# A change to a kernel

A Trainium2 kernel in raw Bass. Each change is traced through the code before it is run; then its result is given, and at the end why.

## The inputs

The reference program's inputs, by name, type and shape:

~~~text
x: float32 [1, 2048, 256]
ctx_1024: float32 [1, 1601, 256]
L0_attn_w_qkv: float32 [768, 256]
L0_attn_w_out: float32 [256, 256]
L0_attn_b_out: float32 [256]
L0_xattn_w_cq: float32 [256]
L0_xattn_b_cq: float32 []
L0_xattn_w_c: float32 [256]
L0_xattn_b_c: float32 []
L0_xattn_w_q: float32 [256]
L0_xattn_b_q: float32 []
L0_xattn_W_l: float32 [256, 1024]
L0_xattn_b_l: float32 [256]
L0_ffn_Wm: float32 [256, 256]
L0_ffn_bm: float32 [256]
L0_ffn_expert_emb: float32 [32, 16]
L0_ffn_W1: float32 [16, 32, 128]
L0_ffn_b1: float32 [16, 128]
L0_ffn_W2: float32 [16, 128, 32]
L0_ffn_b2: float32 [16, 32]
L0_ffn_Wo: float32 [256, 256]
L0_ffn_bo: float32 [256]
~~~

## The kernel

This version passes the check below. Parts that the changes do not touch are left out, as marked.

~~~python
from contextlib import ExitStack
import concourse.bass as bass
from concourse import mybir
F32 = mybir.dt.float32
F32R = mybir.dt.float32r
BF16 = mybir.dt.bfloat16
ALU = mybir.AluOpType
ACT = mybir.ActivationFunctionType
AX = mybir.AxisListType
P = 128
T = 2048
D = 256
KD = D // P
NB = T // P
CH = 512
NC = T // CH
BPC = CH // P
LN_EPS = 1e-5
NH, HD = 16, 16
HG = 4
NG = NH // HG
VW = HD + 1
SCALE = HD ** -0.5
Q_PART = [0, 1, 2, 0, 1, 0]
K_PART = [0, 0, 0, 1, 1, 2]
KROWS = HD * len(Q_PART)
MROWS = KROWS + 3
L = 1601
LB = (L + P - 1) // P
LLAST = L - (LB - 1) * P
# ... lines 31 to 37 left out
def tokens(c):
    return slice(c * CH, (c + 1) * CH)
def at(i, n=1):
    return bass.ds(i, n)
# ... lines 42 to 47 left out
class Chain:
    def __init__(self, eng, sem, base=0):
        self.eng, self.sem, self.base, self.n = eng, sem, base, 0
    def then(self, instruction):
        instruction.then_inc(self.sem, 1)
        self.n += 1
    def wait(self):
        self.eng.wait_ge(self.sem, self.base + self.n)
    def link(self, instruction):
        self.then(instruction)
        self.wait()
class Phase:
# ... lines 60 to 66 left out
    def sb(self, name, shape, dt=F32):
        return self.stack.enter_context(self.nc.sbuf_tensor(f"{self.name}_{name}", shape, dt))
    def ps(self, name, shape, dt=F32):
        return self.stack.enter_context(self.nc.psum_tensor(f"{self.name}_{name}", shape, dt))
    def sem(self, name):
        return self.stack.enter_context(self.nc.semaphore(f"{self.name}_{name}"))
class LayerNorm:
    def __init__(self, ph, name):
        self.stats, self.mv = ph.sb(name + "_stats", [P, NB, 6]), ph.sb(name + "_mv", [P, NB, 2])
        self.var, self.std, self.rstd = (ph.sb(f"{name}_{n}", [P, NB]) for n in ("var", "std", "rstd"))
        self.stats_done, self.mv_done, self.var_ready, self.std_ready, self.rstd_ready, self.done = (
            ph.sem(f"{name}_{n}") for n in ("stats_done", "mv_done", "var_ready", "std_ready", "rstd_ready", "done"))
    def collect(self, dve, x, c):
        blocks = range(c * BPC, (c + 1) * BPC)
# ... lines 81 to 85 left out
        dve.wait_ge(self.mv_done, (c + 1) * BPC)
        at_c = slice(c * BPC, (c + 1) * BPC)
        dve.tensor_scalar(self.var[:, at_c], self.mv[:, at_c, 1], LN_EPS, None, ALU.add).then_inc(self.var_ready, 1)
    def root(self, act, c):
        at_c = slice(c * BPC, (c + 1) * BPC)
        act.wait_ge(self.var_ready, c + 1)
        act.activation(self.std[:, at_c], self.var[:, at_c], ACT.Sqrt).then_inc(self.std_ready, 1)
    def apply(self, dve, x, out, c):
        at_c = slice(c * BPC, (c + 1) * BPC)
# ... lines 95 to 97 left out
        for b in range(c * BPC, (c + 1) * BPC):
            dve.tensor_scalar(out[:, b, :], x[:, b, :], self.mv[:, b, 0:1], self.rstd[:, b:b + 1],
                              ALU.subtract, ALU.mult).then_inc(self.done, 1)
class Turn:
    def __init__(self, ph, name, banks, ident):
        self.banks, self.ident = banks, ident
        self.turned, self.high_done, self.low_done = (
            ph.sem(f"{name}_{n}") for n in ("turned", "high_done", "low_done"))
    def turn(self, pe, src, c, k, ready=None):
        n = c * KD + k
        if ready is not None:
            pe.wait_ge(ready, (c + 1) * BPC)
        if n >= 2:
            pe.wait_ge(self.low_done, n - 1)
        for j in range(BPC):
            last = pe.transpose(self.banks[n % 2][:, j * P:(j + 1) * P], src[:, c * BPC + j, k * P:(k + 1) * P],
                                self.ident[:, :])
        last.then_inc(self.turned, 1)
    def high(self, act, hi, c, k, plain=None):
        n = c * KD + k
        act.wait_ge(self.turned, n + 1)
        if plain is not None:
            act.activation(plain, self.banks[n % 2], ACT.Copy)
        act.activation(hi, self.banks[n % 2], ACT.Copy).then_inc(self.high_done, 1)
    def low(self, dve, hi, lo, c, k):
        n = c * KD + k
        dve.wait_ge(self.high_done, n + 1)
        dve.tensor_tensor(lo, self.banks[n % 2], hi, ALU.subtract).then_inc(self.low_done, 1)
def phase_qkv(nc, io, keep):
    with Phase(nc, "qkv") as ph:
# ... lines 128 to 131 left out
        xh, xl = ph.sb("xh", [P, KD, T], F32R), ph.sb("xl", [P, KD, T], F32R)
        parts = ph.sb("parts", [P, 3, 3, CH], BF16)
        rem = ph.sb("rem", [P, 3, CH])
        banks = ph.ps("banks", [P, 8, CH])
        ln = LayerNorm(ph, "ln")
        turn = Turn(ph, "turn", (banks[:, 0, :], banks[:, 1, :]), ident)
        w_in, wh_done, w_split, qk_ready, p1_ready, r1_ready, p2_ready, p3_ready, v_ready, v_out, v_out_act = map(ph.sem, (
            "w_in", "wh_done", "w_split", "qk_ready", "p1_ready", "r1_ready", "p2_ready", "p3_ready", "v_ready", "v_out", "v_out_act"))
        x_in = [ph.sem(f"x_in{c}") for c in range(NC)]
        stored = [ph.sem(f"stored{n}") for n in range(3)]
# ... lines 142 to 146 left out
        def _(sp):
            for c in range(NC):
                sp.dma_start(x[:, c * BPC:(c + 1) * BPC, :],
                             io["x"][tokens(c), :].rearrange("(b p) d -> p b d", p=P)).then_inc(x_in[c], 16)
            for n in range(NQ):
                ft, c = n % FT, n // FT
                sp.wait_ge(p3_ready, n + 1)
                sp.dma_start(io["qk_parts"][ft // KD, :, at((ft % KD) * P, P), tokens(c)].rearrange("a p t -> p a t"),
# ... lines 155 to 158 left out
        def _(pool):
# ... lines 160 to 164 left out
            pool.tensor_tensor(wl[:, :, :], w[:, :, :], wh[:, :, :], ALU.subtract).then_inc(w_split, 1)
        @block.vector
        def _(dve):
# ... lines 168 to 171 left out
            def triple(n):
                dve.wait_ge(p1_ready, n + 1)
                dve.tensor_tensor(rem[:, n % 3, :], banks[:, QB + n % 3, :], parts[:, n % 3, 0, :], ALU.subtract)\
                    .then_inc(r1_ready, 1)
            def finish(n):
                dve.wait_ge(p2_ready, n + 1)
                dve.tensor_tensor(parts[:, n % 3, 2, :], rem[:, n % 3, :], parts[:, n % 3, 1, :], ALU.subtract)\
                    .then_inc(p3_ready, 1)
            def low(c):
                for k in range(KD):
                    turn.low(dve, xh[:, k, tokens(c)], xl[:, k, tokens(c)], c, k)
# ... lines 183 to 199 left out
        def _(act):
            def first(n):
# ... lines 202 to 208 left out
            def high(c):
                for k in range(KD):
                    turn.high(act, xh[:, k, tokens(c)], c, k)
# ... lines 212 to 214 left out
            for c in range(NC):
                for n in range(c * FT, (c + 1) * FT):
                    first(n)
# ... lines 218 to 226 left out
                act.activation(keep["v"][:, b, :], banks[:, VB + b % 3, 0:D], ACT.Copy).then_inc(v_out_act, 1)
        @block.tensor
        def _(pe):
            def turn_chunk(c):
                for k in range(KD):
                    turn.turn(pe, x, c, k, ready=ln.done)
            pe.wait_ge(w_in, 32)
            turn_chunk(0)
            pe.wait_ge(w_split, 1)
            for c in range(NC):
                pe.wait_ge(turn.low_done, (c + 1) * KD)
                for n in range(c * FT, (c + 1) * FT):
                    if n >= 3:
                        pe.wait_ge(r1_ready, n - 2)
                    feat = slice((n % FT) * P, (n % FT + 1) * P)
                    split_product(pe, banks[:, QB + n % 3, :],
                                  [(wh[:, k, feat], wl[:, k, feat], xh[:, k, tokens(c)], xl[:, k, tokens(c)])
                                   for k in range(KD)]).then_inc(qk_ready, 1)
                if c + 1 < NC:
                    turn_chunk(c + 1)
            for b in range(NB):
                if b >= 3:
                    pe.wait_ge(v_out if (b - 3) % 2 else v_out_act, (b - 3) // 2 + 1)
                tok, feat = slice(b * P, (b + 1) * P), slice(2 * D, 3 * D)
                split_product(pe, banks[:, VB + b % 3, 0:D],
                              [(xh[:, k, tok], xl[:, k, tok], wh[:, k, feat], wl[:, k, feat]) for k in range(KD)]).then_inc(v_ready, 1)
def causal_steps():
    return [(qc, kb, max(kb - BPC * qc, 0) * P) for qc in range(NC) for kb in range(BPC * (qc + 1))]
# ... lines 255 to 279 stand in the diff
        vg = ph.sb("vg", [P, NB, HG, 32])
        prob = ph.sb("prob", [P, 3, HG, CH])
# ... lines 282 to 332 stand in the diff
                pool.dma_start(dst[:, :], io[name]).then_inc(constb_in, 16)
            pool.memset(kst[KROWS:MROWS, :], 1.0).then_inc(ones_ready, 1)
        @block.tensor
        def _(pe):
            def max_tile(r, u, bank):
                qb, c, width, h = tiles[u]
                out = banks[:, bank, 0:width]
                diagonal = c == qb // BPC
                last = pe.matmul(out, qst[0:KROWS, at(r * (HG * T) + h * T + qb * P, P)],
                                 kst[0:KROWS, at(r * (HG * T) + h * T + c * CH, width)], start=True, stop=not diagonal)
# ... lines 343 to 372 stand in the diff
                    out = banks[:, S + h, off:CH]
                    diagonal = kb >= BPC * qc
                    last = pe.matmul(out, kst[0:MROWS, at(g * (HG * T) + h * T + kb * P, P)],
                                     qst[0:MROWS, at(g * (HG * T) + h * T + qc * CH + off, CH - off)],
                                     start=True, stop=not diagonal)
                    if diagonal:
                        last = pe.matmul(out[:, 0:P], identb[:, :], mask_kq[:, :], start=False, stop=True)
                last.then_inc(s_ready, 1)
            def values(g, s):
                qc, kb, off = steps[s]
                if s == 0:
                    pe.wait_ge(vg_ready, g + 1)
                if kb == 0:
                    pe.wait_ge(o_copied, FREE + g * NC + qc)
                pe.wait_ge(exp_done, g * (2 * NS) + 2 * (s + 1))
                for h in range(HG):
# ... lines 389 to 401 stand in the diff
                    n = items(g, slots[1], n)
                    if s < NS:
                        scores(g, s, 1)
                    n = items(g, slots[2], n)
                    if s >= LAG:
                        values(g, s - LAG)
                    n = items(g, slots[3], n)
# ... lines 409 to 424 stand in the diff
                for s in range(NS):
                    g = fresh(act, loop, NG - 1)
                    qc, kb, off = steps[s]
                    act.wait_ge(pv_done, FREE + g * NS + max(s - 2, 0))
                    for pair in range(2):
                        act.wait_ge(s_ready, g * (2 * NS) + 2 * s + pair + 1)
                        heads = slice(2 * pair, 2 * pair + 2)
                        act.activation(prob[:, s % 3, heads, off:CH], banks[:, 2 * pair:2 * pair + 2, off:CH], ACT.Exp,
                                       scale=SCALE).then_inc(exp_done, 1)
                        if pair == 0 and s - 3 in last_step:
                            copy_output(g, last_step.index(s - 3))
                copy_output(g, NC - 1)
            def copy_output(g, qc):
                act.wait_ge(pv_done, FREE + g * NS + last_step[qc] + 1)
                act.activation(osb[:, qc % 2, :], banks[:, O, :], ACT.Copy).then_inc(o_copied, 1)
            act.sem_inc(o_copied, FREE)
            with act.Fori(0, NG) as g:
                round_(g)
        @block.vector
        def _(dve):
            def max_tile(r, u, bank):
# ... lines 446 to 463 stand in the diff
                                .rearrange("p b (h d) -> p b h d", h=HG)).then_inc(vg_ready, 1)
            def scale_output(g, qc, bank, n):
                dve.wait_ge(ring_read, FIRST + g * ITEMS + n)
                turned = banks[:, bank, :].rearrange("p (b h d) -> p b h d", b=BPC, h=HG)
                dve.reciprocal(rden[:, :, :], turned[:, :, :, HD]).then_inc(rden_ready, 1)
                dve.wait_ge(rden_ready, g * NC + qc + 1)
                return dve.tensor_tensor(keep["attn"][:, qc * BPC:(qc + 1) * BPC, at(g * (HG * HD), HG * HD)]
# ... lines 471 to 509 stand in the diff
        w, bias, ident = ph.sb("w", [P, KD, D]), ph.sb("bias", [P, D]), ph.sb("ident", [P, P])
        wh, wl = ph.sb("wh", [P, KD, D], F32R), ph.sb("wl", [P, KD, D], F32R)
        ah, al = ph.sb("ah", [P, KD, T], F32R), ph.sb("al", [P, KD, T], F32R)
        banks = ph.ps("banks", [P, 8, CH])
        ln = LayerNorm(ph, "ln")
        turn_a = Turn(ph, "a", (banks[:, 0, :], banks[:, 1, :]), ident)
        turn_c = Turn(ph, "c", (banks[:, 2, :], banks[:, 3, :]), ident)
        w_in, x_in, wh_done, w_split, xb_done, o_ready, o_added = map(ph.sem, (
            "w_in", "x_in", "wh_done", "w_split", "xb_done", "o_ready", "o_added"))
        block = ph.stack.enter_context(nc.Block())
        @block.sync
        def _(sp):
            sp.dma_start(ident[:, :], io["ident"]).then_inc(w_in, 16)
            sp.dma_start(w[:, :, :], io["woutT"].rearrange("(k p) f -> p k f", p=P)).then_inc(w_in, 16)
            sp.dma_start(bias[:, :], io["b_out"].partition_broadcast(P)).then_inc(x_in, 16)
            sp.dma_start(x1[:, :, :], io["x"].rearrange("(b p) d -> p b d", p=P)).then_inc(x_in, 16)
        @block.gpsimd
        def _(pool):
            pool.wait_ge(x_in, 32)
            for b in range(NB):
                pool.tensor_tensor(x1[:, b, :], x1[:, b, :], bias[:, :], ALU.add).then_inc(xb_done, 1)
        @block.vector
        def _(dve):
            dve.wait_ge(w_in, 32)
            dve.tensor_copy(wh[:, :, :], w[:, :, :]).then_inc(wh_done, 1)
            dve.wait_ge(wh_done, 1)
            dve.tensor_tensor(wl[:, :, :], w[:, :, :], wh[:, :, :], ALU.subtract).then_inc(w_split, 1)
            def low_a(c):
                for k in range(KD):
                    turn_a.low(dve, ah[:, k, tokens(c)], al[:, k, tokens(c)], c, k)
            def low_c(c):
                for k in range(KD):
                    turn_c.low(dve, ch[:, k, tokens(c)], cl[:, k, tokens(c)], c, k)
            low_a(0)
            low_a(1)
            for c in range(NC):
                for b in range(c * BPC, (c + 1) * BPC):
# ... lines 547 to 549 left out
                dve.wait_ge(o_added, (c + 1) * BPC)
# ... lines 551 to 558 left out
        def _(act):
            def high_a(c):
                for k in range(KD):
                    turn_a.high(act, ah[:, k, tokens(c)], c, k)
            def high_c(c):
                for k in range(KD):
                    turn_c.high(act, ch[:, k, tokens(c)], c, k, plain=cT[:, k, tokens(c)])
# ... lines 566 to 575 left out
        def _(pe):
            def turn_attention(c):
                for k in range(KD):
                    turn_a.turn(pe, keep["attn"], c, k)
            def turn_norm(c):
                for k in range(KD):
                    turn_c.turn(pe, cn, c, k, ready=ln.done)
            def project(c):
                pe.wait_ge(turn_a.low_done, (c + 1) * KD)
                for b in range(c * BPC, (c + 1) * BPC):
                    if b >= 2:
                        pe.wait_ge(o_added, b - 1)
                    tok = slice(b * P, (b + 1) * P)
# ... lines 589 to 601 left out
def phase_cross(nc, io, keep):
    cT = keep["cT"]
    with Phase(nc, "cross") as ph:
# ... lines 605 to 609 left out
        prob, total, rtotal = ph.sb("prob", [P, L]), ph.sb("total", [P, NB]), ph.sb("rtotal", [P, NB])
        pTh, pTl = ph.sb("pTh", [P, LB, P], F32R), ph.sb("pTl", [P, LB, P], F32R)
        banks = ph.ps("banks", [P, 8, CH])
# ... lines 613 to 615 left out
        rows = lambda t: P if t < LB - 1 else LLAST
        in_, q_in, split_s, split_done, cw_s, cw_ready, s_ready, nm_ready, exp_done, turned, high_done, low_done, \
            o_ready, r_ready, o_done, qT_split = map(ph.sem, (
                "in", "q_in", "split_s", "split_done", "cw_s", "cw_ready", "s_ready", "nm_ready", "exp_done", "turned",
# ... lines 620 to 630 left out
        def _(pool):
# ... lines 632 to 635 left out
            pool.tensor_tensor(ql[:, 0:LB - 1, :], q[:, 0:LB - 1, :], qh[:, 0:LB - 1, :], ALU.subtract).then_inc(split_done, 1)
            pool.tensor_tensor(ql[0:LLAST, LB - 1, :], q[0:LLAST, LB - 1, :], qh[0:LLAST, LB - 1, :],
                               ALU.subtract).then_inc(split_done, 1)
        @block.vector
        def _(dve):
            def weigh(i, first=False):
                for k in range(KD):
                    dve.tensor_scalar(cw[:, k, :], cT[:, k, at(i * P, P)], wcol[:, 0, k:k + 1], wcol[:, 1, k:k + 1],
# ... lines 644 to 647 left out
                dve.tensor_tensor(cwl[:, :, :], cw[:, :, :], cwh[:, :, :], ALU.subtract).then_inc(cw_ready, 1)
            def maximum(i):
                dve.wait_ge(s_ready, i + 1)
                dve.tensor_reduce(keep["nmax"][:, at(i)], banks[:, S:S + 4, :].rearrange("p b c -> p (b c)")[:, 0:L],
                                  AX.X, ALU.max, negate=True).then_inc(nm_ready, 1)
            def low(i):
                for g, ts in enumerate(GROUPS):
                    dve.wait_ge(high_done, i * NGR + g + 1)
                    r = rows(ts[-1])
                    dve.tensor_tensor(pTl[0:r, ts[0]:ts[-1] + 1, :], banks[0:r, R + g % 2, 0:len(ts) * P]
                                      .rearrange("p (t c) -> p t c", c=P), pTh[0:r, ts[0]:ts[-1] + 1, :],
                                      ALU.subtract).then_inc(low_done, 1)
            def normalise(i):
                dve.reciprocal(rtotal[:, at(i)], total[:, at(i)]).then_inc(r_ready, 1)
                dve.wait_ge(r_ready, i + 1)
                dve.wait_ge(o_ready, i + 1)
                dve.tensor_scalar(keep["c2q"][:, at(i), :].rearrange("p a d -> p (a d)"), banks[:, O, 0:D],
                                  rtotal[:, at(i)], None, ALU.mult).then_inc(o_done, 1)
# ... lines 666 to 670 left out
            dve.tensor_tensor(qTl[:, :, :], qT[:, :, :], qTh[:, :, :], ALU.subtract).then_inc(qT_split, 1)
# ... lines 672 to 684 left out
        def _(act):
            def exponent(i):
                act.wait_ge(nm_ready, i + 1)
                act.activation(prob[:, :], banks[:, S:S + 4, :].rearrange("p b c -> p (b c)")[:, 0:L], ACT.Exp,
                               bias=keep["nmax"][:, at(i)], accum_out=total[:, at(i)]).then_inc(exp_done, 1)
            def high(i):
                for g, ts in enumerate(GROUPS):
                    act.wait_ge(turned, i * NGR + g + 1)
                    r = rows(ts[-1])
# ... lines 694 to 701 left out
        def _(pe):
            CHUNKS = [(a, min(a + CH, LPAD)) for a in range(0, LPAD, CH)]
            def score(i, chunk, first=False):
                a, b = CHUNKS[chunk]
                if chunk == 0:
                    pe.wait_ge(cw_ready, i + 1)
                    if not first:
# ... lines 709 to 711 left out
                if chunk == len(CHUNKS) - 1:
                    last.then_inc(s_ready, 1)
            def turn(i, g, first=False):
# ... lines 715 to 718 left out
                for n, t in enumerate(GROUPS[g]):
                    last = pe.transpose(banks[0:rows(t), R + g % 2, n * P:(n + 1) * P], prob[:, t * P:t * P + rows(t)],
                                        ident[:, :])
                last.then_inc(turned, 1)
            def attend(i):
                pe.wait_ge(low_done, (i + 1) * NGR)
                pe.wait_ge(o_done, FREE + i)
                split_product(pe, banks[:, O, 0:D], [(pTh[0:rows(t), t, :], pTl[0:rows(t), t, :], qh[0:rows(t), t, :],
                                                      ql[0:rows(t), t, :]) for t in range(LB)]).then_inc(o_ready, 1)
# ... lines 728 to 745 left out
def phase_fuse(nc, io, keep):
    x1, cn, cT, ch, cl, c2q = (keep[n] for n in ("x1", "cn", "cT", "ch", "cl", "c2q"))
    with Phase(nc, "fuse") as ph:
# ... lines 749 to 763 left out
        in_, chain_s, w_split, xb_done, mul_done, mh_done, ml_done, z_ready, z_added, sm, sm_e, sm_pe, w_fused = map(ph.sem, (
# ... lines 765 to 783 left out
        def _(dve):
            chain = Chain(dve, chain_s)
            dve.wait_ge(in_, 128)
            for b in range(NB):
                if b:
                    chain.wait()
                chain.then(dve.tensor_tensor_reduce(junk[:, :], cn[:, b, :], wc[:, :], 1.0, 0.0, ALU.mult, ALU.add,
                                                    rowc[:, b:b + 1]))
            chain.wait()
            chain.link(dve.tensor_tensor(smax[:, :], rowc[:, :], keep["nmax"][:, :], ALU.subtract))
            for n in range(3):
                chain.link(dve.tensor_scalar(smax[:, :], smax[:, :], bs[:, n:n + 1], None, ALU.add))
            dve.tensor_reduce(one[:, 0:1], smax[:, :], AX.X, ALU.max).then_inc(sm, 1)
            low_parts = slice(KD, 3 * KD)
            chain.link(dve.tensor_copy(wh[:, low_parts, :], w[:, low_parts, :]))
            dve.tensor_tensor(wl[:, low_parts, :], w[:, low_parts, :], wh[:, low_parts, :], ALU.subtract).then_inc(w_split, 1)
            dve.wait_ge(sm_pe, 1)
            dve.tensor_reduce(one[0:1, 1:2], banks[0:1, SM, 0:P], AX.X, ALU.max, negate=True).then_inc(sm, 1)
# ... lines 802 to 812 left out
            chain.wait()
            chain.link(dve.tensor_copy(wh[:, 0:KD, :], w[:, 0:KD, :]))
            dve.tensor_tensor(wl[:, 0:KD, :], w[:, 0:KD, :], wh[:, 0:KD, :], ALU.subtract).then_inc(w_fused, 1)
            def low_q(c):
                for k in range(KD):
# ... lines 818 to 821 left out
                    dve.tensor_tensor(mul[:, k, :], turn_q.banks[n % 2], cT[:, k, tokens(c)], ALU.mult).then_inc(mul_done, 1)
                    turn_q.low(dve, qTh[:, c % 2, k, :], qTl[:, c % 2, k, :], c, k)
                for k in range(KD):
                    dve.wait_ge(mh_done, c * KD + k + 1)
                    dve.tensor_tensor(ml[:, c % 2, k, :], mul[:, k, :], mh[:, c % 2, k, :], ALU.subtract).then_inc(ml_done, 1)
# ... lines 827 to 830 left out
            for c in range(NC):
# ... lines 832 to 837 left out
                dve.wait_ge(z_added, (c + 1) * BPC)
# ... lines 839 to 844 left out
        def _(act):
            act.wait_ge(sm, 3)
            act.activation(e[:, :], smax[:, :], ACT.Exp, bias=one[:, 2:3], accum_out=one[:, 3:4]).then_inc(sm_e, 1)
            def high_q(c):
                for k in range(KD):
                    if c >= 2:
                        act.wait_ge(z_ready, (c - 1) * BPC)
# ... lines 852 to 867 left out
        def _(pe):
# ... lines 869 to 889 left out
            def fuse(c):
# ... lines 891 to 895 left out
                for b in range(c * BPC, (c + 1) * BPC):
                    if b >= 2:
                        pe.wait_ge(z_added, b - 1)
                    tok, own = slice(b * P, (b + 1) * P), slice((b % BPC) * P, (b % BPC + 1) * P)
# ... lines 900 to 913 left out
def phase_route(nc, io, keep):
    nh, nl, stack, wT = (keep[n] for n in ("nh", "nl", "stack", "wT"))
    with Phase(nc, "route") as ph:
        ident, identb = ph.sb("ident", [P, P]), ph.sb("identb", [P, P], BF16)
# ... lines 918 to 927 left out
        X, GB, TB = 0, 2, 4
        in_, chain_s, w_split, h_ready, th_done, tl_done, stacked0, stacked1, g_ready, shifted, expd, w1_done, rem_done, \
            w2_done, w3_done, turned, copied, identb_in = map(ph.sem, (
# ... lines 931 to 951 left out
        def _(pool):
            pool.dma_start(identb[:, :], io["ident"]).then_inc(identb_in, 16)
        @block.vector
        def _(dve):
            chain = Chain(dve, chain_s)
# ... lines 957 to 959 left out
            dve.tensor_tensor(wl[:, :, :], w[:, :, :], wh[:, :, :], ALU.subtract).then_inc(w_split, 1)
            dve.tensor_tensor(gl[:, :], gw[:, :], gh[:, :], ALU.subtract).then_inc(w_split, 1)
# ... lines 962 to 970 left out
            def pair(n):
                dve.wait_ge(th_done, n + 1)
                dve.scalar_tensor_tensor(out=tl[:, n % 2, :], in0=banks[:, X + n % 2, :], scalar=bcol[:, n % KD:n % KD + 1],
                                         in1=th[:, n % 2, :], op0=ALU.add, op1=ALU.subtract).then_inc(tl_done, 1)
            for c in range(NC):
# ... lines 976 to 980 left out
                dve.tensor_tensor(row["shifted"][:, :, :], gates, spread(col["max"]), ALU.subtract).then_inc(shifted, 1)
                dve.wait_ge(expd, c + 1)
                chain.link(dve.tensor_reduce(col["sum"][:, :], row["expd"][:, :, :], AX.X, ALU.add))
# ... lines 984 to 989 left out
                chain.link(dve.tensor_tensor(row["first"][:, :, :], row["first"][:, :, :], row["second"][:, :, :], ALU.add))
                if c >= 1:
                    dve.wait_ge(rem_done, c)
                dve.tensor_tensor(row["wgt"][:, :, :], row["first"][:, :, :], row["prob"][:, :, :], ALU.mult).then_inc(w1_done, 1)
                dve.wait_ge(w2_done, 2 * c + 1)
                wide = lambda n: row[n][:, :, :].rearrange("p (b q h) e -> p b q (h e)", b=BPC, q=FH // 2)
                dve.tensor_tensor(wide("rem"), wide("wgt"), parts[:, :, :, 0, :], ALU.subtract).then_inc(rem_done, 1)
                dve.wait_ge(w2_done, 2 * c + 2)
                dve.tensor_tensor(parts[:, :, :, 2, :], wide("rem"), parts[:, :, :, 1, :], ALU.subtract).then_inc(w3_done, 1)
        @block.scalar
        def _(act):
            act.wait_ge(in_, 80)
            for c in range(NC):
                for k in range(KD):
# ... lines 1004 to 1008 left out
                    act.activation(th[:, n % 2, :], banks[:, X + n % 2, :], ACT.Identity, bias=bcol[:, k:k + 1]).then_inc(th_done, 1)
# ... lines 1010 to 1019 left out
                for q in range(FH // 2):
                    src = banks[0:96, TB + q // 2, :].bitcast(BF16)[:, (q % 2) * CH:(q % 2 + 1) * CH]
                    act.activation(wT[:, c * 2 + q // 2, q % 2, :], src, ACT.Copy).then_inc(copied, 1)
        @block.tensor
        def _(pe):
# ... lines 1025 to 1027 left out
            def product(c):
                for k in range(KD):
# ... lines 1030 to 1033 left out
                    split_product(pe, banks[:, X + n % 2, :], [(wh[:, j, feat], wl[:, j, feat], nh[:, j, tokens(c)],
                                                                nl[:, j, tokens(c)]) for j in range(KD)]).then_inc(h_ready, 1)
# ... lines 1036 to 1043 left out
            def turn(c):
# ... lines 1045 to 1059 left out
def phase_experts(nc, io, keep):
# ... lines 1061 to 1068 left out
    with Phase(nc, "ffn") as ph:
# ... lines 1070 to 1082 left out
        A, B, W = 0, 6, 7
        in_, wo_in, w1_split, w1_ready, wo_split, a_ready, gelu_done, b_ready, wide_ready, wide_copied, prod_ready, \
            added, sum_ready, comb_out, comb_high, comb_low, x_ready, out_ready, out_added, stored, spread_in = map(ph.sem, (
# ... lines 1086 to 1098 left out
        def wait_from(eng, sem, value, r):
            if not isinstance(r, int) or value > 0:
                eng.wait_ge(sem, value)
        @block.sync
        def _(sp):
# ... lines 1104 to 1108 left out
            for c in range(NC):
                sp.wait_ge(out_added, (c + 1) * BPC)
                sp.dma_start(io["out"][c * CH:(c + 1) * CH, :].rearrange("(b p) d -> p b d", p=P),
                             x2[:, c * BPC:(c + 1) * BPC, :]).then_inc(stored, 16)
# ... lines 1113 to 1130 left out
        def _(pe):
            def first(r, n, e):
# ... lines 1133 to 1139 left out
            def widen(r, i, combined_before=None):
# ... lines 1141 to 1144 left out
                pe.matmul(banks[:, W, :], spread_w[:, h * NEG + n % NEG, :],
                          wT[:, at(r), n // NEG, :].rearrange("p a t -> p (a t)"), start=True, stop=True).then_inc(wide_ready, 1)
# ... lines 1147 to 1162 left out
            def round_(loop, lone=False):
                for j in range(NHALF):
                    r = fresh(pe, loop, R - 1, 1)
                    for e in range(2):
                        first(r, j // 2, 2 * (j % 2) + e)
                    combined_before = None
                    if j == COMBINE[0]:
                        combine(r, 0, r * NHALF + j - 1)
                        combined_before = 2 * r + 1
                    if j == COMBINE[1] and not lone:
                        combine(r - 1, 1, r * NHALF + j - 1)
                        combined_before = 2 * r
                    if j >= 2 or not lone:
                        second(*back(r, j, 2))
                    if j >= 1 or not lone:
                        widen(*back(r, j, 1), combined_before)
# ... lines 1179 to 1190 left out
            for b in range(NB):
# ... lines 1192 to 1194 left out
                for k in range(KD):
                    own = at(((b // BPC) * KD + k) * CH + (b % BPC) * P, P)
# ... lines 1197 to 1199 left out
        def _(act):
            def gelu(r, n, e):
# ... lines 1202 to 1205 left out
                pair = A + 2 * pair_of(x)
# ... lines 1207 to 1218 left out
        def _(dve):
# ... lines 1220 to 1238 left out
            def copy_combined(r, q):
                dve.wait_ge(sum_ready, 2 * r + q + 1)
                wait_from(dve, comb_low, 2 * r + q, r)
                rows = slice(64 * q, 64 * q + 64)
                dve.tensor_copy(combined[rows, :], banks[rows, W, :]).then_inc(comb_out, 1)
            def split_combined(r, q):
                rows, own = slice(64 * q, 64 * q + 64), at(r * CH, CH)
                dve.wait_ge(comb_out, 2 * r + q + 1)
                dve.tensor_copy(high[rows, own], combined[rows, :]).then_inc(comb_high, 1)
                dve.wait_ge(comb_high, 2 * r + q + 1)
                dve.tensor_tensor(low[rows, own], combined[rows, :], high[rows, own], ALU.subtract).then_inc(comb_low, 1)
            def round_(loop, lone=False):
                for j in range(NHALF):
                    r = fresh(dve, loop, R - 1, 1)
                    now = None
                    if j == COMBINE[0]:
                        now = (r, 0)
                    if j == COMBINE[1] and not lone:
                        now = (r - 1, 1)
                    if now:
                        copy_combined(*now)
                    if j >= 2 or not lone:
                        weigh(*back(r, j, 2))
                    if j >= 1 or not lone:
                        copy_wide(*back(r, j, 1))
                    if now:
                        split_combined(*now)
# ... lines 1266 to 1268 left out
            dve.tensor_tensor(w1[64:96, :, :].rearrange("p e i -> p (e i)"), w1f[64:96, :],
                              w1[64:96, :, :].rearrange("p e i -> p (e i)"), ALU.subtract).then_inc(w1_ready, 1)
# ... lines 1271 to 1274 left out
            dve.tensor_tensor(wol[:, :, :], wo[:, :, :], woh[:, :, :], ALU.subtract).then_inc(wo_split, 1)
# ... lines 1276 to 1294 left out
def program(nc, io, stop_after=99):
    keep = {}
    with ExitStack() as stack:
        def sb(name, shape, dt=F32):
            keep[name] = stack.enter_context(nc.sbuf_tensor("keep_" + name, shape, dt))
# ... lines 1300 to 1308 left out
        with ExitStack() as inner:
            keep["cT"] = inner.enter_context(nc.sbuf_tensor("keep_cT", [P, KD, T], F32))
            keep["nmax"] = inner.enter_context(nc.sbuf_tensor("keep_nmax", [P, NB], F32))
# ... lines 1312 to 1356 left out
    io = {}
    for name, a in arrays.items():
        io[name] = nc.dram_tensor(f"in_{name}", a.shape, _mybir.dt.from_np(a.dtype), kind="ExternalInput").ap()
    for name, (shape, dt) in SCRATCH.items():
        io[name] = nc.dram_tensor(f"scratch_{name}", shape, dt, kind="Internal").ap()
# ... lines 1362 to 1368 left out
    io = declare(nc, arrays)
# ... lines 1370 to 1372 left out
~~~

## The check

Each version is built for the chip and then run in the instruction-level simulator with its race detector on. The run must end, and the outputs must be finite and agree with the reference within bounds. A version can fail by a data race, a semaphore race, a deadlock, NaN or inf, wrong values, a read of memory that it has not written, or a refusal by the build. The simulator fills memory that was never written with NaN and refuses most reads of bytes that still belong to an earlier tile.

## Change 1, to the kernel above

~~~diff
--- before.py
+++ after.py
@@ -255,25 +255,33 @@
 def max_tiles():
     return [(qb, c, min(CH, (qb + 1) * P - c * CH), h)
             for qb in range(NB) for c in range(qb // BPC + 1) for h in range(HG)]
-def ring_items(steps, tiles, lag, both):
-    ns = len(steps)
-    plan = [[[], [], [], []] for _ in range(ns + lag)]
-    if both:
-        done = ns - 5
-        weights = [(CH - off + 64) * w for _, _, off in steps[:done] for w in (2, 1, 1)]
-        costs = [64 + width for _, _, width, _ in tiles]
-        u, given, due = 0, 0.0, 0.0
-        for slot, weight in enumerate(weights):
-            due += sum(costs) * weight / sum(weights)
-            while u < len(tiles) and (given + costs[u] / 2 <= due or slot == len(weights) - 1):
-                plan[slot // 3][slot % 3].append(("max", u))
-                given += costs[u]
-                u += 1
-        plan[done + 1][2].append(("rows", 0))
+def ring_items(steps, tiles, ahead, lag):
+    ns, wait = len(steps), 6
+    chunk_end = {max(u for u, tile in enumerate(tiles) if tile[0] // BPC == qc): qc for qc in range(NC)}
+    def with_rows(run):
+        items, pending = [], []
+        for n, (a, u) in enumerate(run):
+            items.append(("max", a, u))
+            if u in chunk_end:
+                pending.append((n + wait, ("rows", a, chunk_end[u])))
+            if pending and pending[0][0] <= n:
+                items.append(pending.pop(0)[1])
+        assert not pending
+        return items
+    before = with_rows([(0, u) for u in range(ahead)])
+    items = with_rows([(0, u) for u in range(ahead, len(tiles))] + [(1, u) for u in range(ahead)])
+    cost = lambda item: 64 + tiles[item[2]][2] if item[0] == "max" else 300
+    weights = [(CH - off + 64) * w for _, _, off in steps for w in (2, 1, 1)]
+    plan, given, due, total = [[[], [], [], []] for _ in range(ns + lag)], 0.0, 0.0, sum(map(cost, items))
+    for slot, weight in enumerate(weights):
+        due += total * weight / sum(weights)
+        while items and (given + cost(items[0]) / 2 <= due or slot == len(weights) - 1):
+            given += cost(items[0])
+            plan[slot // 3][slot % 3].append(items.pop(0))
     for qc in range(NC):
         last = max(i for i, step in enumerate(steps) if step[0] == qc)
-        plan[min(last + 4, ns + lag - 1)][3].append(("out", qc))
-    return plan
+        plan[min(last + 4, ns + lag - 1)][3].append(("out", 0, qc))
+    return before, plan
 def phase_attention(nc, io, keep):
     with Phase(nc, "att") as ph:
         qst, kst = ph.sb("qst", [P, NH * T], BF16), ph.sb("kst", [P, NH * T], BF16)
@@ -282,51 +290,67 @@
         osb = ph.sb("osb", [P, 2, CH])
         rden = ph.sb("rden", [P, BPC, HG])
         pmax = ph.sb("pmax", [P, HG * NB, NC])
-        nmax = ph.sb("nmax", [P, HG * NB])
-        nrem = ph.sb("nrem", [P, HG * NB])
-        npart = ph.sb("npart", [P, 3, HG * NB], BF16)
-        NTURN = 3 * HG * NB // 2
-        NROW = [[(0, 0, 64)], [(0, 64, 96), (1, 0, 32)], [(1, 32, 96)]]
+        NU = HG * BPC
+        NTURN = 96
+        nmax, nrem = ph.sb("nmax", [P, HG, BPC]), ph.sb("nrem", [P, HG, BPC])
+        nparts = ph.sb("nparts", [P, NTURN], BF16)
+        npart = nparts[:, 0:3 * NU].rearrange("p (a h b) -> p a h b", a=3, h=HG)
         nrow = ph.sb("nrow", [NTURN, 2, P], BF16)
         ident, identb = ph.sb("ident", [P, P]), ph.sb("identb", [P, P], BF16)
         mask_qk, mask_kq = ph.sb("mask_qk", [P, P], BF16), ph.sb("mask_kq", [P, P], BF16)
         banks = ph.ps("banks", [P, 8, CH])
         S, O, RING = 0, 4, (5, 6, 7)
-        const_in, stack_in, ones_ready, pmax_ready, vg_zero, ring_ready, ring_read, chain_s, nm_split, nm_in, \
+        const_in, stack_in, ones_ready, pmax_ready, vg_zero, ring_ready, ring_read, chain_s, nm_split, \
             vg_ready, s_ready, exp_done, pv_done, o_copied, rden_ready, constb_in = map(ph.sem, (
                 "const_in", "stack_in", "ones_ready", "pmax_ready", "vg_zero", "ring_ready",
-                "ring_read", "dve_chain", "nm_split", "nm_in", "vg_ready", "s_ready",
+                "ring_read", "dve_chain", "nm_split", "vg_ready", "s_ready",
                 "exp_done", "pv_done", "o_copied", "rden_ready", "constb_in"))
+        nm_in = [ph.sem(f"nm_in{p}") for p in range(2)]
+        first_in = [ph.sem(f"first_in{c}") for c in range(NC)]
         steps, tiles = causal_steps(), max_tiles()
         NS, NM = len(steps), len(tiles)
         last_step = [max(i for i, s in enumerate(steps) if s[0] == qc) for qc in range(NC)]
         LAG = 2
-        FIRST = NM + 1
-        plans = {both: ring_items(steps, tiles, LAG, both) for both in (True, False)}
-        ITEMS = sum(len(slot) for step in plans[True] for slot in step)
+        AHEAD = next(u for u, tile in enumerate(tiles) if tile[0] == NB - 5)
+        before, plan = ring_items(steps, tiles, AHEAD, LAG)
+        last_plan = [[[item for item in slot if not item[1]] for slot in step] for step in plan]
+        flat = lambda p: [item for step in p for slot in step for item in slot]
+        FIRST, ITEMS = len(before), len(flat(plan))
         assert ITEMS % len(RING) == 0
-        ROWS_AT = [item for step in plans[True] for slot in step for item in slot].index(("rows", 0))
+        PARTS_IN = 2 * len(Q_PART) * 16
+        ROWS_IN = 3 * HG * 16
+        need_next = next(s for s, step in enumerate(plan) for slot in step for item in slot if item[1])
+        def rows_at(g, qc):
+            if ("rows", 0, qc) in before:
+                return before.index(("rows", 0, qc)) if g == 0 else FIRST + (g - 1) * ITEMS + flat(plan).index(("rows", 1, qc))
+            return FIRST + g * ITEMS + flat(plan if g < NG - 1 else last_plan).index(("rows", 0, qc))
         CHAIN = 4
         block = ph.stack.enter_context(nc.Block())
         @block.sync
         def _(sp):
             sp.dma_start(ident[:, :], io["ident"]).then_inc(const_in, 16)
-            for g in range(NG):
-                if g >= 1:
-                    sp.wait_ge(stack_in, g * (2 * len(Q_PART) * 16))
+            def load(g, own, sem):
                 for side, (dst, which) in enumerate(((qst, Q_PART), (kst, K_PART))):
                     for j, part in enumerate(which):
-                        src = io["qk_parts"][side, part, g * (HG * HD):(g + 1) * (HG * HD), :]
+                        src = io["qk_parts"][side, part, g * (HG * HD):(g + 1) * (HG * HD), own]
                         out = dst[j * HD:(j + 1) * HD, g * (HG * T):(g + 1) * (HG * T)]
-                        sp.dma_start(out.rearrange("d (h t) -> d h t", h=HG),
-                                     src.rearrange("(h d) t -> d h t", h=HG)).then_inc(stack_in, 16)
+                        sp.dma_start(out.rearrange("d (h t) -> d h t", h=HG)[:, :, own],
+                                     src.rearrange("(h d) t -> d h t", h=HG)).then_inc(sem, 16)
+            for c in range(NC):
+                load(0, tokens(c), first_in[c])
             for g in range(NG):
-                sp.wait_ge(ring_read, FIRST + ((g - 1) * ITEMS + ROWS_AT + 1 if g else 0))
-                for part in range(3):
-                    for turn, a, b in NROW[part]:
-                        first = (turn * NTURN + a - part * HG * NB) * P
-                        out = qst[KROWS + part:KROWS + part + 1, at(g * (HG * T) + first, (b - a) * P)]
-                        sp.dma_start(out.rearrange("a (n t) -> a n t", t=P), nrow[a:b, turn, :]).then_inc(nm_in, 16)
+                for qc in range(NC):
+                    sp.wait_ge(ring_read, rows_at(g, qc) + 1)
+                    for part in range(3):
+                        for h in range(HG):
+                            own = (g * HG + h) * T + qc * CH
+                            sp.dma_start(qst[KROWS + part:KROWS + part + 1, own:own + CH].rearrange("a (b t) -> a b t", t=P),
+                                         nrow[part * NU + h * BPC:part * NU + (h + 1) * BPC, qc % 2, :])\
+                                .then_inc(nm_in[qc % 2], 16)
+                    if qc == 1 and g + 1 < NG:
+                        if g >= 1:
+                            sp.wait_ge(stack_in, g * PARTS_IN)
+                        load(g + 1, slice(0, T), stack_in)
         @block.gpsimd
         def _(pool):
             for dst, name in ((identb, "ident"), (mask_qk, "mask_qk"), (mask_kq, "mask_kq")):
@@ -343,30 +367,28 @@
                 if diagonal:
                     last = pe.matmul(out[:, width - P:width], identb[:, :], mask_qk[:, :], start=False, stop=True)
                 return last
-            def turn_maxima(r, bank):
-                pe.wait_ge(nm_split, r + 1)
-                columns = npart[:, :, :].rearrange("p a n -> p (a n)")
+            def turn_maxima(r, qc, bank):
+                pe.wait_ge(nm_split, r * NC + qc + 1)
                 rowbank = banks[0:NTURN, bank, :].bitcast(BF16)
-                for half in range(2):
-                    last = pe.transpose(rowbank[:, half * P:(half + 1) * P], columns[:, half * NTURN:(half + 1) * NTURN],
-                                        identb[:, :])
-                return last
+                return pe.transpose(rowbank[:, 0:P], nparts[:, :], identb[:, :])
             def turn_output(g, qc, bank):
                 pe.wait_ge(o_copied, FREE + g * NC + qc + 1)
                 for j in range(BPC):
                     last = pe.transpose(banks[:, bank, j * P:(j + 1) * P], osb[:, qc % 2, j * P:(j + 1) * P], ident[:, :])
                 return last
             def items(g, slot, n):
-                for kind, what in slot:
+                for kind, ahead, what in slot:
                     pe.wait_ge(ring_read, FIRST + g * ITEMS + n - len(RING) + 1)
                     bank = RING[(FIRST + n) % len(RING)]
-                    last = (max_tile(g + 1, what, bank) if kind == "max" else
-                            turn_maxima(g + 1, bank) if kind == "rows" else turn_output(g, what, bank))
+                    last = (max_tile(g + ahead, what, bank) if kind == "max" else
+                            turn_maxima(g + ahead, what, bank) if kind == "rows" else turn_output(g, what, bank))
                     last.then_inc(ring_ready, 1)
                     n += 1
                 return n
             def scores(g, s, pair):
                 qc, kb, off = steps[s]
+                if kb == 0 and pair == 0:
+                    pe.wait_ge(nm_in[qc % 2], g * (NC // 2 * ROWS_IN) + (qc // 2 + 1) * ROWS_IN)
                 if s >= 1:
                     pe.wait_ge(exp_done, g * (2 * NS) + 2 * (s - 1) + pair + 1)
                 for h in (2 * pair, 2 * pair + 1):
@@ -389,13 +411,12 @@
                     last = pe.matmul(banks[32 * h:32 * h + 32, O, off:CH], vg[:, kb, h, :], prob[:, s % 3, h, off:CH],
                                      start=kb == 0, stop=kb == BPC * qc + BPC - 1)
                 last.then_inc(pv_done, 1)
-            def round_(g, both):
-                pe.wait_ge(nm_in, (g + 1) * 64)
-                if both:
-                    pe.wait_ge(stack_in, (g + 2) * (2 * len(Q_PART) * 16))
+            def round_(g, plan):
                 n, loop = 0, g
-                for s, slots in enumerate(plans[both]):
+                for s, slots in enumerate(plan):
                     g = fresh(pe, loop, NG - 2)
+                    if s == need_next and plan is not last_plan:
+                        pe.wait_ge(stack_in, (g + 1) * PARTS_IN)
                     n = items(g, slots[0], n)
                     if s < NS:
                         scores(g, s, 0)
@@ -409,16 +430,18 @@
             pe.sem_inc(pv_done, FREE)
             pe.wait_ge(const_in, 16)
             pe.wait_ge(constb_in, 48)
-            pe.wait_ge(stack_in, 2 * len(Q_PART) * 16)
-            for n in range(FIRST):
+            for n, (kind, _, what) in enumerate(before):
                 if n >= len(RING):
                     pe.wait_ge(ring_read, n - len(RING) + 1)
                 bank = RING[n % len(RING)]
-                (max_tile(0, n, bank) if n < NM else turn_maxima(0, bank)).then_inc(ring_ready, 1)
+                if kind == "max":
+                    pe.wait_ge(first_in[tiles[what][0] // BPC], PARTS_IN)
+                (max_tile(0, what, bank) if kind == "max" else turn_maxima(0, what, bank)).then_inc(ring_ready, 1)
+            pe.wait_ge(first_in[NC - 1], PARTS_IN)
             pe.wait_ge(ones_ready, 1)
             with pe.Fori(0, NG - 1) as g:
-                round_(g, True)
-            round_(NG - 1, False)
+                round_(g, plan)
+            round_(NG - 1, last_plan)
         @block.scalar
         def _(act):
             def round_(loop):
@@ -446,18 +469,23 @@
                 qb, c, width, h = tiles[u]
                 n = h * NB + qb
                 return dve.tensor_reduce(pmax[:, n, c:c + 1], banks[:, bank, 0:width], AX.X, ALU.max)
-            def split_maxima(r, reduced):
-                chain = Chain(dve, chain_s, r * CHAIN)
+            def ends_chunk(u):
+                return u == NM - 1 or tiles[u + 1][0] // BPC > tiles[u][0] // BPC
+            def split_maxima(r, qc, reduced):
+                chain = Chain(dve, chain_s, (r * NC + qc) * CHAIN)
                 dve.wait_ge(ring_read, reduced)
-                chain.link(dve.tensor_reduce(nmax[:, :], pmax[:, :, :], AX.X, ALU.max, negate=True))
-                chain.link(dve.tensor_copy(npart[:, 0, :], nmax[:, :]))
-                chain.link(dve.tensor_tensor(nrem[:, :], nmax[:, :], npart[:, 0, :], ALU.subtract))
-                chain.link(dve.tensor_copy(npart[:, 1, :], nrem[:, :]))
+                own = pmax[:, :, :].rearrange("p (h n) c -> p h n c", h=HG)[:, :, qc * BPC:(qc + 1) * BPC, :]
+                chain.link(dve.tensor_reduce(nmax[:, :, :], own, AX.X, ALU.max, negate=True))
+                chain.link(dve.tensor_copy(npart[:, 0, :, :], nmax[:, :, :]))
+                chain.link(dve.tensor_tensor(nrem[:, :, :], nmax[:, :, :], npart[:, 0, :, :], ALU.subtract))
+                chain.link(dve.tensor_copy(npart[:, 1, :, :], nrem[:, :, :]))
                 assert chain.n == CHAIN
-                dve.tensor_tensor(npart[:, 2, :], nrem[:, :], npart[:, 1, :], ALU.subtract).then_inc(nm_split, 1)
-            def copy_maxima(bank):
+                dve.tensor_tensor(npart[:, 2, :, :], nrem[:, :, :], npart[:, 1, :, :], ALU.subtract).then_inc(nm_split, 1)
+            def copy_maxima(r, qc, bank):
+                if not isinstance(r, int) or r * NC + qc >= 2:
+                    dve.wait_ge(nm_in[qc % 2], r * (NC // 2 * ROWS_IN) + qc // 2 * ROWS_IN)
                 rowbank = banks[0:NTURN, bank, :].bitcast(BF16)
-                return dve.tensor_copy(nrow[:, :, :], rowbank[:, 0:2 * P].rearrange("n (a q) -> n a q", a=2))
+                return dve.tensor_copy(nrow[:, qc % 2, :], rowbank[:, 0:P])
             def group_values(g):
                 dve.wait_ge(pv_done, FREE + g * NS)
                 dve.tensor_copy(vg[:, :, :, 0:HD], keep["v"][:, :, at(g * (HG * HD), HG * HD)]
@@ -471,39 +499,40 @@
                                          .rearrange("p b (h d) -> p b h d", h=HG), turned[:, :, :, 0:HD],
                                          rden[:, :, :].unsqueeze(3).broadcast_to([P, BPC, HG, HD]), ALU.mult)
             def items(g, slot, n):
-                for kind, what in slot:
+                for kind, ahead, what in slot:
                     dve.wait_ge(ring_ready, FIRST + g * ITEMS + n + 1)
                     bank = RING[(FIRST + n) % len(RING)]
-                    last = (max_tile(g + 1, what, bank) if kind == "max" else
-                            copy_maxima(bank) if kind == "rows" else scale_output(g, what, bank, n))
+                    last = (max_tile(g + ahead, what, bank) if kind == "max" else
+                            copy_maxima(g + ahead, what, bank) if kind == "rows" else scale_output(g, what, bank, n))
                     last.then_inc(ring_read, 1)
                     n += 1
-                    if kind == "max" and what == NM - 1:
-                        split_maxima(g + 1, FIRST + g * ITEMS + n)
+                    if kind == "max" and ends_chunk(what):
+                        split_maxima(g + ahead, tiles[what][0] // BPC, FIRST + g * ITEMS + n)
                 return n
-            def round_(g, both):
+            def round_(g, plan):
                 n, loop = 0, g
-                for s, slots in enumerate(plans[both]):
+                for s, slots in enumerate(plan):
                     g = fresh(dve, loop, NG - 2)
                     if s == 1:
                         group_values(g)
                     for slot in slots:
                         n = items(g, slot, n)
             dve.memset(pmax[:, :, :], NEGBIG).then_inc(pmax_ready, 1)
+            dve.memset(nparts[:, :], 0.0).then_inc(pmax_ready, 1)
             dve.memset(vg[:, :, :, :], 0.0).then_inc(vg_zero, 1)
             dve.wait_ge(vg_zero, 1)
             dve.memset(vg[:, :, :, HD:VW], 1.0).then_inc(vg_zero, 1)
             dve.wait_ge(vg_zero, 2)
-            dve.wait_ge(pmax_ready, 1)
-            for n in range(FIRST):
+            dve.wait_ge(pmax_ready, 2)
+            for n, (kind, _, what) in enumerate(before):
                 dve.wait_ge(ring_ready, n + 1)
                 bank = RING[n % len(RING)]
-                (max_tile(0, n, bank) if n < NM else copy_maxima(bank)).then_inc(ring_read, 1)
-                if n == NM - 1:
-                    split_maxima(0, NM)
+                (max_tile(0, what, bank) if kind == "max" else copy_maxima(0, what, bank)).then_inc(ring_read, 1)
+                if kind == "max" and ends_chunk(what):
+                    split_maxima(0, tiles[what][0] // BPC, n + 1)
             with dve.Fori(0, NG - 1) as g:
-                round_(g, True)
-            round_(NG - 1, False)
+                round_(g, plan)
+            round_(NG - 1, last_plan)
 def phase_projection(nc, io, keep):
     x1, cn, cT, ch, cl = (keep[n] for n in ("x1", "cn", "cT", "ch", "cl"))
     with Phase(nc, "proj") as ph:
~~~

### Trace

1. Hunks in order.
 - `ring_items` returns `before` and one `plan` of triples (kind, ahead, index), with a "rows" item per query chunk.
 - `nmax`, `nrem`, `nparts`/`npart` and `nrow` become per-chunk. `nm_in` becomes two semaphores, and `first_in` adds four.
 - SP: `load` is chunked for group 0, and row DMAs go per chunk and head.
 - PE: `turn_maxima`, `items`, `scores`, `round_` and the prologue change.
 - DVE: `ends_chunk`, `split_maxima`, `copy_maxima`, `items`, `round_`, the memsets and the prologue change.

2. Plan counts. NB is 16, so tiles per qb are 4 (qb 0-3), 8, 12 and 16: NM = 16+32+48+64 = 160. `AHEAD` is the first tile of qb 11: 16+32+36 = 84. Chunk ends are u = 15, 47, 95, 159. `before` holds 84 tiles plus rows 0 (after u=21) and rows 1 (after u=53), so FIRST = 86. The loop list holds 76 own tiles, 84 next-group tiles and four rows, and four outs are added: ITEMS = 168, a multiple of 3. `pending` empties in both calls (last pop at n=129 of 160).

3. Does `last_plan` match? It drops items with ahead 1. It keeps tiles 84-159, rows 2 and 3, and the four ("out", 0, qc). Rows 3 is appended after six next-group tiles but carries ahead 0, so it stays. PE and DVE both walk `last_plan` with their own `n`, so the banks `RING[(FIRST + n) % 3]` agree.

4. Can PE ask for rows too late or in a cycle? `scores` waits at kb 0, pair 0 on `nm_in[qc % 2]`. Steps for qc 2 begin at step 12 and for qc 3 at step 24. Step weights per chunk are 1536, 3840, 6144 and 8448, sum 19968. Item costs: own tiles 40704, next-group tiles 39168, rows 1200, total 81072. Rows 2 sits near 6912+4032+300 = 11244, or 13.9%, while step 12 starts at 26.9%. Rows 3 sits near 43000, or 53%, while step 24 starts at 57.7%, so it lands around step 21. Both are issued on PE before the waiting step.

5. `nm_in` values. Each (g, qc) sends 3*4 DMAs of 16 = 192 = `ROWS_IN`. A parity gets two chunks per group, or 384. PE for (0,0) waits 192 on semaphore 0; for (0,2), 384; for (3,3), 3*384+384 = 1536 on semaphore 1, the final total. DVE before overwriting `nrow[:, qc % 2, :]` for (0,2) waits 192; for (1,0) waits 384. These are exactly the earlier DMAs of that parity.

6. Could increments from two batches mix? The Trainium skill's DMA page warns that DMAs in flight on one semaphore can fill one another's counts. DMAs of (g, qc+2) wait for `ring_read` of their copy, and that copy first waits for the full count of (g, qc). Only one batch per parity is therefore in flight. For `stack_in`, `load(2)` follows `sp.wait_ge(stack_in, 192)` and `load(3)` follows 384. Each `first_in[c]` takes 12 DMAs, and PE waits for all 192.

7. SP waits. `rows_at(0,0)` is an index in `before`; for g=1 it is FIRST + 0*ITEMS + the index of ("rows",1,0) in `plan`; rows 2 and 3 use FIRST + g*ITEMS + their index, with `last_plan` for g=3. SP order (0,0),(0,1),load 1,(0,2),(0,3),(1,0) equals ring order, since rows (0,3) at n=81 precedes rows (1,0) at n=97. DVE's wait at (1,0) needs the (0,2) DMAs, which SP issues after `load(1)` with no further wait on PE, so no cycle forms.

8. Removed round waits: `nm_in` and the `stack_in` wait for the next group. Who now guards group g+1's `qst` and `kst`? `if s == need_next and plan is not last_plan: pe.wait_ge(stack_in, (g + 1) * PARTS_IN)` stands ahead of the step's first item; in round 0 it wants 192, which is `load(1)`. `load(1)` is issued after rows (0,1) from `before`. For group 0, a tile of chunk c waits `first_in[c]`, and lower chunks were waited earlier in tile order. `first_in[3]` is waited before the loop, and it covers own tiles 84 onward.

9. Could the row DMA collide with PE reads? It writes partitions 96-98 of the chunk's own columns. Maxima read only `0:KROWS` = 0:96; scores read 0:99 of their own chunk after the wait in step 4. Rows of `kst` 96-98 still come from the pool memset, under `ones_ready`.

10. Row layout. `npart` is `(a h b)` over 48 columns, so transposed row a*16+h*4+b. The DMA reads `nrow[part*16 + h*4 : +4, qc % 2, :]` into 512 columns at `(g*4+h)*2048 + qc*512`, as `(b t)`. The element order matches. Columns 48-95 of `nparts` are zeroed by the memset. DVE waits `pmax_ready` 2 before any split, and PE reaches the transpose only through `nm_split`.

11. `nparts` reuse: may DVE's next split overwrite it while PE transposes? The transpose signals `ring_ready`, and DVE waits for that item before the copy. The next split lies later in DVE order: chunk 0 copied after u=21, chunk 1 split after u=47; rows 2 before tile 159; rows 3 at n=81, next split at n=91. The previous final subtraction, which reads `nrem` and writes part 2, is also finished, because PE waited on its `nm_split`.

12. Chain values. Splits run (0,0),(0,1),(0,2),(0,3),(1,0) and so on, four links each, base `(r*NC+qc)*4`: 0, 4, 8, 12, 16. PE's `nm_split` target `r*NC+qc+1` follows the same count. `ends_chunk(what)` is true at 15, 47, 95, 159, so each split fires once. Its `ring_read` target is taken after `n += 1`, covering the last reduce.

13. `pmax` across groups: the next group's tiles 0-83 overwrite qb 0-10 while own tiles are finished. The qb 8-10 entries of the current group were read by split (g,2) at u=95, before the next-group tiles start, and its links waited for the read. Unused chunk columns keep NEGBIG.

14. Operands. The reduce input is [128,4,4,4] on axis X, output [128,4,4], legal for VectorE. The transpose takes [128,96] bf16 to [96,128] in a bitcast bank, unit step and even count, the pattern the PSUM page calls exact. `nrow` DMAs stay in SBUF. Buffers shrink, so no space sum is needed. `isinstance(r, int)` skips the wait only for prologue chunks 0 and 1, where `nrow` is unused.

15. Output items: "out" stays alone in slot 3 at `min(last + 4, ns + lag - 1)` (7, 15, 27, 41). `scale_output` still waits `ring_read` for the preceding item, so `rden` is free. Output 3 at step 41 follows `values(g, 39)` of that step. The definitions of `fresh` and `FREE` are left out; their use is unaltered.

16. Weighing: no fault was followed to a failure. The riskiest new access is DVE's overwrite of `nrow[:, qc % 2, :]` while row DMAs of two chunks earlier could still read it; `dve.wait_ge(nm_in[qc % 2], r * (NC // 2 * ROWS_IN) + qc // 2 * ROWS_IN)` closes it. The forecast is that the version passes.

Verdict before the run: it passes the check (chance of passing: 87 in 100).

### Result

The version passed the check.

## Why change 1 passed

A near version deadlocked:

~~~text
DeadlockException: Deadlock detected!
simulate(): machine quiescent with 7 timeline(s) still parked — deadlock:
  Core 0: PE waits for SP, SP waits for DVE, DVE waits for PE.
  The program has branches, so an instruction said to be still to come may never run.
  Core 0: PE is stuck at I-14293 (FusedRegOps, just before kernel.py:397): att_nm_in1 (Sem144) is 192 and must be >= 384. SP I-796 (DMACopy, kernel.py:347) would add 16, but SP is stuck at it; 83 more instructions would add to it.
[cut]
~~~

From that version to this one:

~~~diff
--- before.py
+++ after.py
@@ -312,5 +312,5 @@
         last_step = [max(i for i, s in enumerate(steps) if s[0] == qc) for qc in range(NC)]
         LAG = 2
-        AHEAD = next(u for u, tile in enumerate(tiles) if tile[0] == NB - 6)
+        AHEAD = next(u for u, tile in enumerate(tiles) if tile[0] == NB - 5)
         before, plan = ring_items(steps, tiles, AHEAD, LAG)
         last_plan = [[[item for item in slot if not item[1]] for slot in step] for step in plan]
~~~

The easiest break is the place of `("rows", 0, 3)` in PE's own order. `scores` waits on `nm_in[qc % 2]` at `kb == 0 and pair == 0`, and `round_` runs `items(g, slots[0], n)` before that call but slots 1 and 2 after it. So PE must issue the rows item by slot 0 of step 24. This rule comes from the code.

`AHEAD = next(u for u, tile in enumerate(tiles) if tile[0] == NB - 5)` keeps it early. The cost ahead of the item is 40704+300+1408 = 42412. Its midpoint, 42562 of 81072, maps to 10483 of 19968, which is slot 2 of step 20. Step 24 starts at 11520.

With `NB - 6` the own tiles cost 47104. The midpoint 48962 maps to 12059, slot 2 of step 24, behind the wait. The message fits: `att_nm_in1` is 192 and must be >= 384, the value for g = 0, qc = 3. PE waits for SP's row DMAs, SP for DVE's `ring_read`, DVE for PE's `ring_ready`. The slot positions are computed from the printed code.

The trace in hindsight. The forecast was right. Step 4 decided it, testing rows against the waiting score step, though step 16 called the `nrow` overwrite riskiest. False details: step 4, "6912+4032+300 = 11244, or 13.9%": six tiles of qb 12 follow, so 6912+3456+300 = 10668, 13.2%. Step 4, "around step 21": step 20, slot 2. Step 7, "with no further wait on PE": SP first meets `sp.wait_ge(ring_read, rows_at(g, qc) + 1)`, whose item PE issues; it precedes (1,0) in ring order, so no cycle forms. Step 15 is right that the definitions of `fresh` and `FREE` are not printed; that is a limit of the trace, not an error. The result settles the simulator's order and values, nothing on the chip.

To carry over. When planned work is interleaved with waits in one engine's order, compute the slot of each item that a wait depends on and check that it comes before the wait, again whenever a constant such as `AHEAD` shifts the plan.
